# A change to a kernel

A Trainium2 kernel in raw Bass. Each change is traced through the code before it is run; then its result is given, and at the end why.

## The inputs

The reference program's inputs, by name, type and shape:

~~~text
L0_attn_x: float32 [2, 1024, 128]
L0_attn_Wq: float32 [128, 128]
L0_attn_bq: float32 [128]
L0_attn_Wk: float32 [128, 128]
L0_attn_bk: float32 [128]
L0_attn_Wv: float32 [128, 128]
L0_attn_bv: float32 [128]
L0_ffn_router_w: float32 [8, 128]
L0_ffn_w1: float32 [8, 128, 512]
L0_ffn_b1: float32 [8, 512]
L0_ffn_w2: float32 [8, 512, 128]
L0_ffn_b2: float32 [8, 128]
L0_c: float32 [2, 128]
L0_wmod: float32 [128, 768]
L1_attn_Wq: float32 [128, 1024]
L1_attn_Wk: float32 [128, 1024]
L1_attn_Wv: float32 [128, 1024]
L1_attn_Wo: float32 [1024, 128]
L1_attn_rel_emb: float32 [32, 16]
L1_ffn_wi: float32 [512, 128]
L1_ffn_bi: float32 [512]
L1_ffn_wo: float32 [128, 512]
L1_ffn_bo: float32 [128]
L1_ffn_lora_A: float32 [8, 16, 128]
L1_ffn_lora_B: float32 [8, 512, 16]
L1_ffn_gate_w: float32 [8, 128]
L1_ffn_gate_b: float32 [8]
L1_c: float32 [2, 128]
L1_wmod: float32 [128, 768]
~~~

## The kernel

This version passes the check below. Parts that the changes do not touch are left out, as marked.

~~~python
from contextlib import ExitStack
import numpy as np
import concourse.bass as bass
from concourse import mybir
F32 = mybir.dt.float32
F32R = mybir.dt.float32r
BF16 = mybir.dt.bfloat16
U32 = mybir.dt.uint32
I32 = mybir.dt.int32
ALU = mybir.AluOpType
ACT = mybir.ActivationFunctionType
AX = mybir.AxisListType
P = 128
B, S, D = 2, 1024, 128
TB = S // P
NT = B * TB
E = 8
F = 512
FC = F // P
N = B * S
CAP = -(-3 * N // (2 * E))
# ... lines 22 to 26 left out
EPS = 1e-5
# ... lines 28 to 49 left out
def build(nc, rel_hot, L0_attn_x, L0_attn_Wq, L0_attn_bq, L0_attn_Wk, L0_attn_bk, L0_attn_Wv, L0_attn_bv,
# ... lines 51 to 54 left out
    with ExitStack() as ctx:
# ... lines 56 to 64 left out
        with nc.sbuf_tensor("rows_mod", [P, NT, D], F32) as rows_mod:
            pass
        masked = sb("masked", [P, 2, 2, 512], F32R)
        with nc.sbuf_tensor("arena", [P, 8 * N], F32) as arena:
# ... lines 69 to 75 left out
        mod = sb("mod", [P, 2, B, 4, D])
        modc = sb("modc", [P, 2, 4, B])
        bst = sb("bst", [P, NT, 6])
        mv = sb("mv", [P, NT, 2])
# ... lines 80 to 83 left out
        with nc.sbuf_tensor("first", [P, 4, S], F32) as first:
            pass
        qk0 = sb("qk0", [P, 4, S], F32R)
        with nc.sbuf_tensor("probsT", [P, 2, 2, TB, P], F32) as probsT:
# ... lines 88 to 100 left out
        st = sb("st", [P, 8, NT])
        iota8 = st[:, 1, 0:E]
# ... lines 103 to 110 left out
        before = part(arena, 15876, 64).bitcast(BF16)
        ones = part(arena, 15940, 64).bitcast(BF16)
        hot1b = part(arena, 16004, 68).bitcast(BF16).rearrange("p (t e) -> p t e", e=E)
# ... lines 114 to 116 left out
        iota_c = part(arena, 16120, E)
# ... lines 118 to 137 left out
        tmp1 = tmp[:, 0:NT, :]
        rows0 = first[:, 0:2, :].rearrange("p a (t d) -> p (a t) d", d=D)
# ... lines 140 to 144 left out
        rt = V1[:, 1, 1:7, :].rearrange("p a (t e) -> p a t e", e=E)
        routers = (rt, V1[:, 0, 1:7, :].rearrange("p a (t e) -> p a t e", e=E))
# ... lines 147 to 150 left out
        zero_rows = part(arena, 11264, E * CAP)
        SC = [ps("SC0", 2 * 512), ps("SC1", 2 * 512)]
        PTW = ps("PT", 2 * 512)
        PT = [PTW[:, 0:512], PTW[:, 512:1024]]
# ... lines 155 to 157 left out
        four = [PT[0], PT[1], CX[:, :], MI[:, :]]
        vec_banks = [PT[0], SC[0][:, 0:512], PT[1], SC[1][:, 0:512]]
        four_sc = [SC[0][:, 0:512], SC[0][:, 512:1024], SC[1][:, 0:512], SC[1][:, 512:1024]]
        sems = {}
        def ev(name):
            if name not in sems:
                sems[name] = ctx.enter_context(nc.semaphore("s_" + name))
            return sems[name]
        C_B1, C_BQ, C_BK, C_BI, C_C, C_RW, C_GW, NROWS = 0, 32, 33, 34, 38, 42, 50, 58
        C_BQS = 58
        WI, LA, WO, LB = 0, 4, 5, 9
        def y_bank(k, t):
            return (MI if k == 3 and t >= 2 else CX)[:, t * P:(t + 1) * P]
        def bc_rows(ap, n):
# ... lines 172 to 177 stand in the diff
            return 2 * (k // 2) + 1 - k % 2
# ... lines 179 to 185 stand in the diff
        fill_banks = [PT[0], PT[1], four_sc[3], CX[:, :], MI[:, :], four_sc[1],
                      PT[1], four_sc[1], four_sc[3], four_sc[2], PT[1], four_sc[1]]
        order0 = list(range(TB)) + list(range(NT - 1, TB - 1, -1))
        issued0 = (0, 1, 3, 4, 2, 5, 6, 7, 8, 9, 10, 11)
# ... lines 190 to 196 left out
        def load_weights(sp, p):
            for n, w in enumerate((L1_attn_Wq, L1_attn_Wk, L1_attn_Wv)):
                sp.dma_start(wpair[:, p % 2, n, :], w[:, bass.ts(p, P)]).then_inc(ev("ld_pair"), 16)
# ... lines 200 to 204 left out
        def slots_of(u):
            return {1: second_slots, 2: third_slots}.get(u, chunk_slots)
# ... lines 207 to 221 left out
        def rows_bank(n, k):
            if n == 3 and k >= 2:
                return (MI[:, :], PT[1])[k - 2]
            if n == 2 and k >= 2:
                return MI[:, :]
            if n == 0:
                return four_sc[(0, 1, 1, 3)[k]]
            if n == 1:
                return four_sc[(3, 1, 0, 2)[k]]
            return four_sc[k]
# ... lines 232 to 248 left out
        def dve_chunk(dve, u, c):
# ... lines 250 to 254 left out
            dve.scalar_tensor_tensor(out=qk[u % 2][:, k + 1, q * CK:(q + 1) * CK], in0=chunk_bank(u, c),
                                     scalar=-1.0 if kind == "q" else 1.0,
                                     in1=qk[u % 2][:, k, q * CK:(q + 1) * CK].bitcast(F32),
                                     op0=ALU.mult, op1=ALU.subtract).then_inc(ev("low_out"), 1)
        def pool_chunk(pool, u, c):
# ... lines 260 to 269 left out
            pool.tensor_tensor(qk[u % 2][:, k + 1, at], raw_qk[:, c % 2, :], qk[u % 2][:, k, at].bitcast(F32),
                               ALU.subtract).then_inc(ev("low_out"), 1)
        def pe_chunk(pe, u, c):
# ... lines 273 to 276 left out
            if c == 0 and u == 1:
                pe.wait_ge(ev("hT_ready"), 12)
# ... lines 279 to 301 left out
        def pe_scores(pe, n):
# ... lines 303 to 307 left out
            if n == 0:
                pe.wait_ge(ev("hT_ready"), 10)
# ... lines 310 to 406 left out
        def act_turned_half(act, n):
# ... lines 408 to 410 left out
            act.copy(turned_out(n, 1)[:, 1, :, :], PT[1][:, :].rearrange("p (t q) -> p t q", t=TB)).then_inc(ev("ptB_half"), 1)
# ... lines 412 to 442 left out
        def dve_biased(dve, n, hd):
# ... lines 444 to 450 left out
            dve.tensor_tensor_reduce(soft[:, n % RING, hd, :], SC[hd][:, :], strips[:, u // B % 2, hd, i * P:i * P + S], 1.0, 3.4e38,
                                     ALU.add, ALU.min, nmax[:, j:j + 1]).then_inc(ev("nmax_done"), 1)
        def dve_turned(dve, n):
# ... lines 454 to 456 left out
            dve.tensor_copy(turned_out(n, 1)[:, 0, :, :], PT[0][:, :].rearrange("p (t q) -> p t q", t=TB)).then_inc(ev("ptB_out"), 1)
        def dve_wo(dve, g):
# ... lines 459 to 461 left out
            for hd, bank in ((1, MI[:, 0:2 * P]), (0, CX[:, 2 * P:4 * P])):
                dve.wait_ge(ev("woA_full" if hd == 0 else "woB_full"), g + 1)
                dve.tensor_tensor(wo_out[:, g % 2, hd, :, :], bank.rearrange("p (t d) -> p t d", d=D),
                                  bc_rows(rinv[:, hd, 2 * g % 8:2 * g % 8 + 2], D),
                                  ALU.mult).then_inc(ev("woA_out" if hd == 0 else "woB_out"), 1)
        def dve_slot(dve, n):
# ... lines 468 to 472 left out
            if n >= 4 and n % 2 == 0:
                g = (n - 4) // 2
                dve.wait_ge(ev("exp_done"), 4 * g + 4)
                if g >= 4:
# ... lines 477 to 483 stand in the diff
                        ins.then_inc(ev("h_ready"), 1)
            if 0 <= n < TILES:
                dve_turned(dve, n)
        def pool_add(pool, g):
# ... lines 488 to 490 left out
            pool.tensor_tensor(x[:, t0:t0 + 2, :], x[:, t0:t0 + 2, :], wo_out[:, g % 2, 1, :, :], ALU.add).then_inc(ev("x_half"), 1)
            pool.wait_ge(ev("x_half"), g + 1)
            pool.wait_ge(ev("woA_out"), g + 1)
            pool.tensor_tensor(x[:, t0:t0 + 2, :], x[:, t0:t0 + 2, :], wo_out[:, g % 2, 0, :, :], ALU.add).then_inc(ev("x_added"), 1)
# ... lines 495 to 502 left out
        def _(sp):
            sp.dma_start(x[:, tiles(0), :], L0_attn_x[0].rearrange("(t p) d -> p t d", p=P)).then_inc(ev("ld_x0"), 16)
# ... lines 505 to 515 left out
            sp.dma_start(x[:, tiles(1), :], L0_attn_x[1].rearrange("(t p) d -> p t d", p=P)).then_inc(ev("ld_x1"), 16)
# ... lines 517 to 525 left out
            sp.dma_start(slots_in[0:E * CAP, :].rearrange("(p r) d -> p (r d)", p=P), zero_rows).then_inc(ev("slots_zeroed"), 16)
# ... lines 527 to 530 left out
            sp.wait_ge(ev("scattered"), 16 * NT)
            for e in range(E):
                sp.dma_start(slot_rows[:, e * CT:(e + 1) * CT, :],
                             slots_in[e * CAP:(e + 1) * CAP, :].rearrange("(t p) d -> p t d", p=P)).then_inc(ev("slots_loaded%d" % e), 16)
            sp.wait_ge(ev("pv0"), NT)
            sp.wait_ge(ev("scores0"), NT)
# ... lines 537 to 565 left out
        def _(pool):
            steps = [0]
            def link(ins):
                steps[0] += 1
                ins.then_inc(ev("pool_step"), 1)
                pool.wait_ge(ev("pool_step"), steps[0])
            link(pool.memset(ident[:, :], 0.0))
            pool.affine_select(out=ident[:, :], in_=ident[:, :], compare_op=ALU.not_equal, fill=1.0, base=0,
                               pattern=[[-1, P]], channel_multiplier=1).then_inc(ev("consts"), 1)
            link(pool.memset(mask0, 0.0))
            pool.affine_select(out=mask0[:, S - P:S], in_=mask0[:, S - P:S], compare_op=ALU.is_ge, fill=FAR, base=0,
                               pattern=[[-1, P]], channel_multiplier=1).then_inc(ev("consts"), 1)
            link(pool.memset(before, 1.0))
            pool.affine_select(out=before, in_=before, compare_op=ALU.is_gt, fill=0.0, base=0,
                               pattern=[[1, P]], channel_multiplier=-1).then_inc(ev("consts"), 1)
            pool.memset(hot1b[:, 0, :], 0.0).then_inc(ev("consts"), 1)
            pool.memset(ones, 1.0).then_inc(ev("consts"), 1)
            pool.iota(iota8, [[1, E]], base=-E, channel_multiplier=0,
                      allow_small_or_imprecise_dtypes=True).then_inc(ev("consts"), 1)
            pool.iota(iota_n, [[P, NT]], base=E * CAP, channel_multiplier=1,
                      allow_small_or_imprecise_dtypes=True).then_inc(ev("consts"), 1)
            pool.iota(iota_c, [[CAP, E]], base=0, channel_multiplier=0,
                      allow_small_or_imprecise_dtypes=True).then_inc(ev("consts"), 1)
            pool.memset(zero_rows, 0.0).then_inc(ev("zeros"), 1)
            def gate(layer, m, scratch):
                g = mod[:, layer, :, m, :]
                up, down, pos = [scratch[:, 2 * k:2 * k + 2, :] for k in range(3)]
                pool.tensor_scalar(pos, g, 0.0, None, ALU.is_ge)
                pool.tensor_scalar(up, g, 0.25, None, ALU.max)
                link(pool.tensor_scalar(down, g, -0.25, None, ALU.min))
                link(pool.tensor_tensor(up, up, down, ALU.subtract))
                link(pool.tensor_tensor(up, up, pos, ALU.mult))
                link(pool.tensor_tensor(g, up, down, ALU.add))
            def inverse_roots(some):
                var, half, y, t = st[:, 2, some], st[:, 3, some], st[:, 5, some], st[:, 4, some]
                link(pool.tensor_scalar(y.bitcast(I32), var.bitcast(I32), -0.5, 1597463007.0, ALU.mult, ALU.add))
                link(pool.tensor_scalar(half, var, -0.5, None, ALU.mult))
                for k in range(3):
                    link(pool.tensor_tensor(t, y, y, ALU.mult))
                    link(pool.tensor_tensor(t, t, half, ALU.mult))
                    link(pool.tensor_scalar(t, t, 1.5, None, ALU.add))
                    ins = pool.tensor_tensor(y, y, t, ALU.mult)
                    if k < 2:
                        link(ins)
                ins.then_inc(ev("inverse_ready"), 1)
            def scatter(b):
                pool.wait_ge(ev("slot_numbers"), b + 1)
# ... lines 613 to 620 stand in the diff
            pool.tensor_tensor(bvg, bc_tiles(bvb, B), mod[:, 0, :, 0, :], ALU.mult).then_inc(ev("gate0_folded"), 1)
            gate(0, 3, rows_mod)
            link(pool.tensor_scalar(mod[:, 0, :, 2, :], mod[:, 0, :, 2, :], 1.0, None, ALU.add))
            pool.sem_inc(ev("mod0_ready"), 1)
            pool.wait_ge(ev("var_ready"), batches_until(1, 0))
            inverse_roots(tiles(0))
# ... lines 627 to 632 stand in the diff
            scatter(1)
            pool.wait_ge(ev("mod_copied"), 4)
            gate(1, 0, tmp[:, 24:30, :])
            pool.wait_ge(ev("ld_wo"), 16)
            for b in range(B):
                pool.tensor_tensor(wog[:, b, :, :], woall[:, :, :], bc_tiles(mod[:, 1, b, 0, :], PAIRS), ALU.mult).then_inc(ev("wog_ready"), 1)
            gate(1, 3, tmp[:, 24:30, :])
            pool.sem_inc(ev("mod1_ready"), 1)
# ... lines 641 to 646 left out
            pool.wait_ge(ev("h_ready"), 10)
            gather(1)
            for q in (2, 3):
                rows_in = tmp1[:, quarter(q), :]
                pool.wait_ge(ev("gathered%d" % q), 16 * 4)
                link(pool.tensor_tensor(rows_in, rows_in, bc_rows(st[:, 7, quarter(q)], D), ALU.mult))
                link(pool.tensor_tensor(rows_in, rows_in, bc_tiles(mod[:, 0, 1, 3, :], 4), ALU.mult))
                pool.tensor_tensor(x[:, quarter(q), :], x[:, quarter(q), :], rows_in, ALU.add).then_inc(ev("x_gathered"), 1)
            pool.wait_ge(ev("var_ready"), batches_until(2, 1))
            inverse_roots(tiles(1))
            def split_weights(w):
# ... lines 658 to 660 left out
                pool.tensor_tensor(w_parts[:, w, 1, :], full, w_parts[:, w, 0, :].bitcast(F32),
                                   ALU.subtract).then_inc(ev("ffn_w_split"), 1)
            def split_rows(k):
                pool.wait_ge(ev("hT_ready"), 12 + k + 1)
                at = slice(k * 512, (k + 1) * 512)
                link(pool.tensor_copy(h_ffn[0][:, at], hT[:, at]))
                pool.tensor_tensor(h_ffn[1][:, at], hT[:, at], h_ffn[0][:, at].bitcast(F32),
                                   ALU.subtract).then_inc(ev("ffn_h_split"), 1)
            def gate_weights():
                pool.wait_ge(ev("wT_ready"), 3)
                for b in range(B):
                    g = mod[:, 1, b, 3, :]
                    link(pool.tensor_tensor(bo_gated[:, b, :], bob, g, ALU.mult))
                    pool.tensor_tensor(bo_gated[:, b, :], bo_gated[:, b, :], bo_gated[:, b, :], ALU.add)
                    pool.tensor_tensor(wo_gated[:, b, :, :], wT[:, WO:WO + FC, :], bc_tiles(g, FC), ALU.mult).then_inc(ev("wo_gated"), 1)
            for n in range(-2, TILES + 4):
# ... lines 677 to 681 left out
                if n == TILES - 4:
                    pool.wait_ge(ev("var_ready"), batches_until(3, 0))
                    inverse_roots(tiles(0))
                if n == TILES - 2:
                    pool.wait_ge(ev("h_ready"), 14)
# ... lines 687 to 692 left out
        def _(act):
# ... lines 694 to 699 left out
            def norm_out(n, batches=(0, 1), halves=(0, 1)):
                layer, m = n // 2, 2 * (n % 2)
                if n == 0:
                    act.wait_ge(ev("modc_ready"), 2)
# ... lines 704 to 710 stand in the diff
                    act.activation(dst, rows_bank(n, k), ACT.Identity,
                                   scale=modc[:, layer, m + 1, k // 2:k // 2 + 1],
                                   bias=modc[:, layer, m, k // 2:k // 2 + 1]).then_inc(ev("hT_ready"), 1)
            def mod_out(layer):
                for b in range(B):
                    act.wait_ge(ev("mod_full"), 2 * layer + b + 1)
                    act.copy(mod[:, layer, b, :, :].rearrange("p m d -> p (m d)"),
                             four_sc[(2, 3, 1, 3)[2 * layer + b]]).then_inc(ev("mod_copied"), 1)
            def fills_out(b):
                for f, (kind, fb, half) in enumerate(fills0):
# ... lines 721 to 723 left out
                    dst = (q0T if kind == "q" else k0T)[:, b * S + half * 512:b * S + half * 512 + 512]
# ... lines 725 to 734 left out
            def turned0(j):
                act.wait_ge(ev("pt0_full"), j + 1)
                if j >= 4:
                    act.wait_ge(ev("pv0"), j - 3)
                at = (j % 4) * TB
                act.copy(tmp[:, at:at + width0(j) // P, :].rearrange("p k q -> p (k q)"),
                         PTW[:, 0:width0(j)]).then_inc(ev("pt0_out"), 1)
            norm_out(0, (0,), (0,))
            mod_out(0)
            norm_out(0, (0,), (1,))
            act.wait_ge(ev("bq_scaled"), 1)
# ... lines 746 to 757 stand in the diff
                    exp0(i)
                if i >= 5:
                    turned0(i - 2)
                if i == 14:
                    norm_out(1, (0,))
            def vec_out(k):
                act.wait_ge(ev("vec_full"), k + 1)
                act.mul(vec_sb[:, k * 512:(k + 1) * 512], vec_banks[k][0:H, :], -1.0).then_inc(ev("vec_ready"), 1)
            def exp_logits0(b):
# ... lines 767 to 774 stand in the diff
            vec_out(3)
            mod_out(1)
            for e in range(E):
                for c in range(FC):
# ... lines 779 to 781 left out
                    act.activation(gelu[:, e % 2, c, 0:CAP], four_sc[c][:, 0:CAP], ACT.Gelu,
                                   bias=cols[:, e * FC + c:e * FC + c + 1]).then_inc(ev("gelu_out"), 1)
            for k in range(2):
                act.wait_ge(ev("var_quarter"), k + 1)
                act.activation(st[:, 3, quarter(k)], st[:, 2, quarter(k)], ACT.Sqrt).then_inc(ev("root_quarter"), 1)
                if k == 0:
                    norm_out(2, (0,), (0,))
# ... lines 789 to 791 left out
            norm_out(2, (0,), (1,))
# ... lines 793 to 803 left out
            norm_out(2, (1,), (0,))
# ... lines 805 to 808 left out
            norm_out(2, (1,), (1,))
# ... lines 810 to 816 left out
            norm_out(3, (0,))
# ... lines 818 to 827 left out
            def relu_out(k, j):
                for c in range(FC):
# ... lines 830 to 833 left out
                    act.activation(act_r[:, j, c, :], four_sc[n % 4], ACT.Relu,
                                   bias=cols[:, C_BI + c:C_BI + c + 1]).then_inc(ev("relu_out"), 1)
            router_exp(2, tiles(0))
# ... lines 837 to 842 left out
            norm_out(3, (1,))
            relu_out(1, 1)
            router_exp(3, tiles(1))
# ... lines 846 to 850 left out
        def _(dve):
            steps = [0]
            def link(ins):
                steps[0] += 1
# ... lines 855 to 865 stand in the diff
                        dve.wait_ge(ev("ld_x%d" % b), 16)
                    if n == 3:
                        dve.wait_ge(ev("x_added"), GROUPS - 4 + 4 * b)
                    for t in range(b * TB, b * TB + TB):
                        ins = dve.bn_stats(bst[:, t, :], x[:, t, :])
                    link(ins)
                    norm_variance(n, b)
            def inverse_roots(some):
                var, half, y, t = st[:, 2, some], st[:, 3, some], st[:, 5, some], st[:, 4, some]
                link(ts(y.bitcast(I32), var.bitcast(I32), -0.5, 1597463007.0, ALU.mult, ALU.add))
                link(ts(half, var, -0.5, None, ALU.mult))
                for _ in range(3):
                    link(tt(t, y, y, ALU.mult))
                    link(tt(t, t, half, ALU.mult))
                    link(dve.scalar_tensor_tensor(out=y, in0=t, scalar=1.5, in1=y, op0=ALU.add, op1=ALU.mult))
            def rows_out(some, h=h):
                for t in range(some.start, some.stop):
                    ins = ts(h[:, t, :], x[:, t, :], mv[:, t, 0:1], st[:, 5, t:t + 1], ALU.subtract, ALU.mult)
                    if t % 4 == 3:
                        ins.then_inc(ev("h_ready"), 1)
            def silu():
                dve.wait_ge(ev("silu_exp"), 1)
                link(ts(siluT, siluT, 1.0, None, ALU.add))
                link(dve.reciprocal(siluT, siluT))
                tt(siluT, siluT, cols[:, C_C:C_C + 4], ALU.mult).then_inc(ev("silu_ready"), 1)
                ts(cols[:, C_BQS:C_BQS + 1], cols[:, C_BQ:C_BQ + 1], -QK_SCALE, None, ALU.mult).then_inc(ev("bq_scaled"), 1)
            def mod_columns(layer):
# ... lines 893 to 895 left out
                ts(modc[:, layer, 1:4:2, :], view[:, 1:4:2, :], 1.0, None, ALU.add).then_inc(ev("modc_ready"), 1)
            def values0(f):
                kind, b, half = fills0[f]
                t0 = b * TB + 4 * half
                dve.wait_ge(ev("gate0_folded"), 1)
                dve.wait_ge(ev("proj0_full"), issued0.index(f) + 1)
                tt(v0[:, t0:t0 + 4, :], fill_banks[f].rearrange("p (t d) -> p t d", d=D), bc_tiles(bvg[:, b, :], 4),
                   ALU.add).then_inc(ev("v0_out"), 1)
            def biased0(i):
# ... lines 905 to 908 left out
                dve.tensor_tensor_reduce(exps0[i % 4][:, 0:w], scores_bank0(i)[:, 0:w], mask0[:, S - w:S], 1.0, 3.4e38,
                                         ALU.add, ALU.min, nmax[:, i % 4:i % 4 + 1]).then_inc(ev("nmax0"), 1)
            def added0(j):
                t = order0[j]
                dve.wait_ge(ev("exp0"), j + 1)
                link(dve.reciprocal(rinv[:, 0, j % 8:j % 8 + 1], rsum[:, 0, j % 8:j % 8 + 1]))
                dve.wait_ge(ev("pv0"), j + 1)
                dve.scalar_tensor_tensor(out=x[:, t, :], in0=CX0[j % 2], scalar=rinv[:, 0, j % 8:j % 8 + 1], in1=x[:, t, :],
                                         op0=ALU.mult, op1=ALU.add).then_inc(ev("att0_out"), 1)
# ... lines 918 to 938 stand in the diff
                dve.wait_ge(ev("logits_full"), b + 1)
                link(red(st[:, 7, some], lg, AX.X, ALU.max))
                link(tt(rt[:, 0, some, :], lg, bc_rows(st[:, 7, some], E), ALU.subtract))
                dve.sem_inc(ev("logits_shifted"), 1)
# ... lines 943 to 953 stand in the diff
                dve.wait_ge(ev("ranks_full"), b + 1)
                link(tt(rt[:, 1, some, :], rt[:, 2, some, :], ranks, ALU.mult))
                link(red(st[:, 4, some], rt[:, 1, some, :], AX.X, ALU.add))
                tt(st[:, 3, some], st[:, 4, some], st[:, 5, some], ALU.is_le)
                link(tt(st[:, 6, some], st[:, 4, some], iota_n[:, some], ALU.subtract))
                link(tt(st[:, 6, some], st[:, 6, some], st[:, 3, some], ALU.mult))
                tt(slot_s[:, some], st[:, 6, some], iota_n[:, some], ALU.add).then_inc(ev("slot_numbers"), 1)
                tt(slot_g[:, some], st[:, 4, some], st[:, 5, some], ALU.min).then_inc(ev("gather_numbers"), 1)
            def slot_weights(b):
                some = tiles(b)
                dve.wait_ge(ev("router_exp"), b + 1)
                link(red(st[:, 6, some], rt[:, 3, some, :], AX.X, ALU.add))
                link(dve.reciprocal(st[:, 6, some], st[:, 6, some]))
# ... lines 967 to 978 stand in the diff
            added0(1)
            values0(8)
            values0(11)
            for i in range(4, NT):
# ... lines 983 to 992 stand in the diff
            stats0(NT - 4)
            router_choice(0)
            added0(NT - 3)
            stats0(NT - 3)
            added0(NT - 2)
            stats0(NT - 2)
# ... lines 999 to 1007 stand in the diff
            tt(rows_mod[:, tiles(1), :], rows_mod[:, tiles(1), :], bc_tiles(mod[:, 0, 1, 1, :], TB), ALU.add).then_inc(ev("rows_mod_ready"), 1)
            router_choice(1)
            slot_places(1)
            for b in range(B):
# ... lines 1012 to 1015 left out
            def norm_scaled(some):
                root, var = st[:, 3, some], st[:, 2, some]
                link(dve.reciprocal(st[:, 4, some], root))
                link(tt(st[:, 4, some], st[:, 4, some], var, ALU.mult))
                link(tt(st[:, 4, some], st[:, 4, some], root, ALU.add))
                link(ts(st[:, 4, some], st[:, 4, some], 0.5, None, ALU.mult))
                link(dve.reciprocal(st[:, 5, some], st[:, 4, some]))
                for t in range(some.start, some.stop):
                    ins = ts(h[:, t, :], x[:, t, :], mv[:, t, 0:1], st[:, 5, t:t + 1], ALU.subtract, ALU.mult)
                    if t % 4 == 3:
                        ins.then_inc(ev("h_ready"), 1)
            def router_shift(step, some, lg):
                r = routers[1]
                dve.wait_ge(ev("logits_full"), step + 1)
                dve.wait_ge(ev("ld_ffn"), 16 * 9)
                link(tt(r[:, 0, some, :], lg, bc_tiles(gbb, some.stop - some.start), ALU.add))
                link(red(st[:, 7, some], r[:, 0, some, :], AX.X, ALU.max))
                tt(r[:, 0, some, :], r[:, 0, some, :], bc_rows(st[:, 7, some], E), ALU.subtract).then_inc(ev("logits_shifted"), 1)
            def router_probs(step, some):
                r = routers[1]
                dve.wait_ge(ev("router_exp"), step + 1)
                link(red(st[:, 6, some], r[:, 1, some, :], AX.X, ALU.add))
                link(dve.reciprocal(st[:, 6, some], st[:, 6, some]))
                link(tt(r[:, 0, some, :], r[:, 1, some, :], bc_rows(st[:, 6, some], E), ALU.mult))
            def first_max(r, some, best, hot):
                n = some.stop - some.start
                link(red(st[:, best, some], r[:, 0, some, :], AX.X, ALU.max))
                link(tt(r[:, 1, some, :], r[:, 0, some, :], bc_rows(st[:, best, some], E), ALU.is_equal))
                link(tt(r[:, 1, some, :], r[:, 1, some, :], bc_tiles(iota8, n), ALU.mult))
                link(red(st[:, 6, some], r[:, 1, some, :], AX.X, ALU.min))
                link(tt(r[:, hot, some, :], bc_tiles(iota8, n), bc_rows(st[:, 6, some], E), ALU.is_equal))
            def router_choices(some):
                r = routers[1]
                first_max(r, some, 7, 2)
                link(dve.scalar_tensor_tensor(out=r[:, 0, some, :], in0=r[:, 2, some, :], scalar=-2.0, in1=r[:, 0, some, :],
                                              op0=ALU.mult, op1=ALU.add))
                first_max(r, some, 5, 3)
                tt(r[:, 3, some, :], r[:, 3, some, :], r[:, 2, some, :], ALU.subtract)
                link(tt(st[:, 7, some], st[:, 7, some], st[:, 5, some], ALU.add))
            def slots_out_of_bank(e):
                dve.wait_ge(ev("slots_turned"), e + 1)
                dve.tensor_copy(slotT[:, e * CAP:(e + 1) * CAP], (CX, MI)[e % 2][:, 0:CAP]).then_inc(ev("slotT_ready"), 1)
            for e in range(2):
                slots_out_of_bank(e)
            for e in range(E):
# ... lines 1061 to 1063 left out
                tt(slot_rows[:, e * CT:(e + 1) * CT, :], PT[e % 2][:, 0:CAP].rearrange("p (t d) -> p t d", d=D),
                   bc_tiles(b2b[:, e, :], CT), ALU.add).then_inc(ev("expert_out"), 1)
            def scaled_tile(t):
                dve.wait_ge(ev("gathered_tile%d" % t), 16)
                return dve.scalar_tensor_tensor(out=tmp1[:, t, :], in0=tmp1[:, t, :], scalar=st[:, 7, t:t + 1],
                                                in1=mod[:, 0, t // TB, 3, :], op0=ALU.mult, op1=ALU.mult)
            def added_tiles(a, b):
                link(tt(x[:, a:b, :], x[:, a:b, :], tmp1[:, a:b, :], ALU.add))
# ... lines 1072 to 1074 left out
                for t in range(a, b):
                    ins = dve.bn_aggr(mv[:, t, :], bst[:, t, :])
                link(ins)
            def quarter_variance(q):
                ts(st[:, 2, quarter(q)], mv[:, quarter(q), 1], EPS, None, ALU.add).then_inc(ev("var_quarter"), 1)
                dve.wait_ge(ev("var_quarter"), q + 1)
            def quarter_rows(q):
                dve.wait_ge(ev("root_quarter"), q + 1)
                norm_scaled(quarter(q))
# ... lines 1084 to 1104 left out
                link(ins)
            dve_slot(dve, -1)
            dve_slot(dve, 0)
            stats_gathered(2)
            dve_slot(dve, 1)
# ... lines 1110 to 1116 stand in the diff
            def spread(k):
                for j in range(2):
                    dve.tensor_copy(hot_wide[:, j, :, :].rearrange("p t (e r) -> p t e r", e=E),
                                    routers[1][:, 2 + j, 4 * k:4 * k + 4, :].unsqueeze(3).to_broadcast([P, 4, E, R])).then_inc(ev("hot_wide"), 1)
            def low_masked(k):
                dve.wait_ge(ev("low_ready"), k + 1)
                tt(lowrank[:, 1, :], MI[:, :], lowrank[:, 0, :].bitcast(F32), ALU.subtract).then_inc(ev("low_split"), 1)
                dve.wait_ge(ev("low_split"), k + 1)
                for j in range(2):
# ... lines 1126 to 1128 left out
                    tt(masked[:, j, 0, :], PT[j][:, :], lowrank[:, 0, :].bitcast(F32), ALU.mult)
                    tt(masked[:, j, 1, :], PT[j][:, :], lowrank[:, 1, :].bitcast(F32), ALU.mult).then_inc(ev("masked"), 1)
            def hidden_sums(k):
                for c in range(FC):
                    dve.wait_ge(ev("relu_out"), 8 * k + FC + c + 1)
                    tt(act_r[:, 0, c, :], act_r[:, 0, c, :], act_r[:, 1, c, :], ALU.add).then_inc(ev("hidden_sum"), 1)
            def x_biased(k):
                dve.wait_ge(ev("wo_gated"), k // 2 + 1)
                for t in range(4 * k, 4 * k + 4):
                    ins = dve.scalar_tensor_tensor(out=x[:, t, :], in0=bo_gated[:, k // 2, :], scalar=st[:, 7, t:t + 1],
                                                   in1=x[:, t, :], op0=ALU.mult, op1=ALU.add)
                link(ins)
            def y_added(k):
                dve.wait_ge(ev("y_full"), k + 1)
                for t in range(4):
                    at = 4 * k + t
                    ins = dve.scalar_tensor_tensor(out=x[:, at, :], in0=y_bank(k, t), scalar=st[:, 7, at:at + 1],
                                                   in1=x[:, at, :], op0=ALU.mult, op1=ALU.add)
                ins.then_inc(ev("y_ready"), 1)
            for n in range(4, TILES + 4):
# ... lines 1149 to 1153 left out
                if n == TILES - 4:
# ... lines 1155 to 1157 left out
                    norm_variance(3, 0)
                if n == TILES - 1:
                    router_shift(2, tiles(0), router_logits(SC[1], TB))
                if n == TILES + 1:
                    router_probs(2, tiles(0))
# ... lines 1163 to 1169 left out
            dve.wait_ge(ev("var_ready"), batches_until(3, 1))
            low_masked(1)
            inverse_roots(tiles(1))
            rows_out(tiles(1))
# ... lines 1174 to 1176 left out
            router_shift(3, tiles(1), router_logits(MI, TB))
            router_probs(3, tiles(1))
            router_choices(tiles(1))
# ... lines 1180 to 1192 left out
        def _(pe):
            mm = pe.matmul
            def keep_clock(bank, n):
                for _ in range(n):
                    mm(bank[:, 0:P], ident[:, :], ident[:, :], start=True, stop=True)
            pe.wait_ge(ev("consts"), 1)
            keep_clock(PT[0], 6)
            pe.wait_ge(ev("ld_rows"), 16 * 8)
            pe.transpose(MI[:, 0:NROWS], rows[0:NROWS, :], ident[0:NROWS, 0:NROWS]).then_inc(ev("rows_turned"), 1)
            keep_clock(PT[0], 3)
# ... lines 1203 to 1211 left out
            def mod_vectors(layer):
                for b in range(B):
                    mm(four_sc[(2, 3, 1, 3)[2 * layer + b]], siluT[:, 2 * layer + b:2 * layer + b + 1].to_broadcast([P, P]),
                       wmod[layer][:, 2 * D:6 * D], start=True, stop=True).then_inc(ev("mod_full"), 1)
            pe.wait_ge(ev("silu_ready"), 1)
# ... lines 1217 to 1228 stand in the diff
            turn_rows(0, 1)
            def fill(f):
                kind, b, half = fills0[f]
                at = b * S + half * 512
                pe.wait_ge(ev("hT_ready"), 2 * b + half + 1)
                if f == 2:
                    pe.wait_ge(ev("mod_copied"), 2)
                if f == 8:
                    pe.wait_ge(ev("hT_ready"), 4)
                if f == 6:
                    pe.wait_ge(ev("qk0_out"), 2)
                if f == 9:
                    pe.wait_ge(ev("nmax0"), 3)
                if f >= 10:
                    pe.wait_ge(ev("qk0_out"), f - 5)
                if kind == "v":
                    pe.wait_ge(ev("gate0_folded"), 1)
                    for t in range(4):
                        ins = mm(fill_banks[f][:, t * P:(t + 1) * P], hT[:, at + t * P:at + (t + 1) * P], w0v[:, b, :],
                                 start=True, stop=True)
                else:
                    ins = mm(fill_banks[f], w0T[:, "qk".index(kind), :], hT[:, at:at + 512], start=True, stop=True)
                ins.then_inc(ev("proj0_full"), 1)
            def scores0(i):
                t = order0[i]
                b, w = t // TB, width0(i)
                if i == 0:
                    pe.wait_ge(ev("mod_copied"), 2)
# ... lines 1257 to 1270 left out
            def turn0(j):
                pe.wait_ge(ev("exp0"), j + 1)
                if j >= 1:
                    pe.wait_ge(ev("pt0_out"), j)
                for t in range(width0(j) // P):
                    ins = pe.transpose(PTW[:, t * P:(t + 1) * P], exps0[j % 4][:, t * P:(t + 1) * P], ident[:, :])
                ins.then_inc(ev("pt0_full"), 1)
            def context0(j):
# ... lines 1279 to 1282 left out
                else:
                    pe.wait_ge(ev("att0_out"), j - 1)
                n = width0(j) // P
                for t in range(n):
# ... lines 1287 to 1301 stand in the diff
                    pe.wait_ge(ev("consts"), 8)
                    pe.wait_ge(ev("base_ready"), 1)
                    pe.wait_ge(ev("hot_ready"), 1)
                else:
                    pe.wait_ge(ev("att0_out"), NT)
                mm(bank, ones, base_b.unsqueeze(1).to_broadcast([P, TB, E]), start=True, stop=False, skip_group_check=True)
                for t in range(b * TB + TB):
                    if t == TB + 1:
                        pe.wait_ge(ev("hot_ready"), 2)
                    at = max(t - b * TB, 0)
                    mm(bank[:, at * E:], ones, hot1b[:, t:t + 1, :].to_broadcast([P, TB - at, E]),
                       start=False, stop=False, skip_group_check=True)
                ins = mm(bank, before, hot1b[:, b * TB + 1:b * TB + TB + 1, :].rearrange("p t e -> p (t e)"), start=False, stop=True,
                         skip_group_check=True)
                ins.then_inc(ev("ranks_full"), 1)
            for f in (0, 1, 3, 4):
                fill(f)
# ... lines 1319 to 1333 stand in the diff
            for i in range(4, NT + 3):
                if i < NT:
                    scores0(i)
                if 5 <= i < NT + 2:
                    turn0(i - 2)
                if i >= 5:
                    context0(i - 3)
                if i == 13:
                    turn_rows(1, 0)
                    turn_rows(1, 1)
                if i == 15:
                    logits0(0)
                if i == 17:
                    ranks0(0)
            def bias_columns(k):
# ... lines 1349 to 1362 stand in the diff
            bias_columns(3)
            pe.wait_ge(ev("ld_wmod1"), 16)
            pe.wait_ge(ev("hot_ready"), 2)
            pe.wait_ge(ev("logits_shifted"), 2)
# ... lines 1367 to 1369 left out
            keep_clock(PT[0], 30)
            pe.wait_ge(ev("scattered"), 16 * NT)
# ... lines 1372 to 1384 left out
            pe.wait_ge(ev("mod_copied"), 4)
            pe.wait_ge(ev("vec_ready"), 4)
            for e in range(E + 1):
                if e < E:
                    pe.wait_ge(ev("slotT_ready"), e + 1)
                    for c in range(FC):
                        if e >= 1:
                            pe.wait_ge(ev("gelu_out"), (e - 1) * FC + c + 1)
                        mm(four_sc[c][:, 0:CAP], w1[:, e, c * P:(c + 1) * P], slotT[:, e * CAP:(e + 1) * CAP],
# ... lines 1394 to 1396 left out
                if e >= 1:
# ... lines 1398 to 1401 left out
                    for t in range(CT):
                        for c in range(FC):
                            ins = mm(PT[d % 2][:, t * P:(t + 1) * P], gelu[:, d % 2, c, t * P:(t + 1) * P], w2[:, d, c, :],
# ... lines 1405 to 1407 left out
            turn_rows(2, 0)
            pe.wait_ge(ev("hT_ready"), 9)
# ... lines 1410 to 1413 left out
            pe.wait_ge(ev("hT_ready"), 10)
# ... lines 1415 to 1428 left out
            pe.wait_ge(ev("hT_ready"), 11)
# ... lines 1430 to 1440 left out
            def router_logits(b, bank):
                pe.wait_ge(ev("hT_ready"), 12 + 2 * b + 2)
# ... lines 1443 to 1445 left out
                ins.then_inc(ev("logits_full"), 1)
# ... lines 1447 to 1551 left out
~~~

## The check

Each version is built for the chip and then run in the instruction-level simulator with its race detector on. The run must end, and the outputs must be finite and agree with the reference within bounds. A version can fail by a data race, a semaphore race, a deadlock, NaN or inf, wrong values, a read of memory that it has not written, or a refusal by the build. The simulator fills memory that was never written with NaN and refuses most reads of bytes that still belong to an earlier tile.

## Change 1, to the kernel above

~~~diff
--- before.py
+++ after.py
@@ -172,6 +172,8 @@
             return ap.unsqueeze(2).to_broadcast([ap.shape[0], ap.shape[1], n])
         def bc_tiles(ap, n):
             return ap.unsqueeze(1).to_broadcast([ap.shape[0], n, ap.shape[1]])
+        def turned_place(n, k):
+            return {(1, 2): 3, (1, 3): 2}.get((n, k), k)
         def gathered_sem(t):
             return "gathered_tile%d" % t if t < TB else "gathered%d" % (t // 4)
         def reversed_block(k):
@@ -179,7 +181,7 @@
         def quarter(k):
             return slice(4 * k, 4 * k + 4)
         def batches_until(n, b):
-            return 2 * n + b + (1 if (n, b) < (2, 0) else 0)
+            return 2 * n + b + 1
         def tiles(b):
             return slice(b * TB, (b + 1) * TB)
         fills0 = [(kind, b, half) for b in range(B) for half in range(2) for kind in "qkv"]
@@ -477,7 +479,7 @@
                     dve.wait_ge(ev("woA_out"), g - 3)
                 dve.reciprocal(rinv[:, :, 2 * g % 8:2 * g % 8 + 2], rsum[:, :, 2 * g % 8:2 * g % 8 + 2]).then_inc(ev("rinv_done"), 1)
             if n == TILES - 2:
-                dve.wait_ge(ev("inverse_ready"), 3)
+                dve.wait_ge(ev("inverse_ready"), 4)
                 for t in range(TB):
                     ins = dve.tensor_scalar(h[:, t, :], x[:, t, :], mv[:, t, 0:1], st[:, 5, t:t + 1], ALU.subtract, ALU.mult)
                     if t % 4 == 3:
@@ -613,8 +615,7 @@
                 for t in range(b * TB, b * TB + TB):
                     pool.indirect_dma_start(slots_in, bass.IndirectOffsetOnAxis(ap=slot_s[:, t:t + 1], axis=0),
                                             rows_mod[:, t, :], None).then_inc(ev("scattered"), 16)
-            pool.wait_ge(ev("mod_copied"), 2)
-            gate(0, 0, rows_mod)
+            pool.wait_ge(ev("gate0_ready"), 1)
             pool.wait_ge(ev("w0T_ready"), 1)
             pool.wait_ge(ev("ld_bv"), 16)
             pool.tensor_tensor(w0v, bc_tiles(w0T[:, 2, :], B), mod[:, 0, :, 0, :], ALU.mult)
@@ -627,6 +628,12 @@
             pool.wait_ge(ev("h_ready"), 6)
             link(pool.tensor_tensor(rows_mod[:, tiles(0), :], rows0[:, tiles(0), :], bc_tiles(mod[:, 0, 0, 2, :], TB), ALU.mult))
             link(pool.tensor_tensor(rows_mod[:, tiles(0), :], rows_mod[:, tiles(0), :], bc_tiles(mod[:, 0, 0, 1, :], TB), ALU.add))
+            pool.wait_ge(ev("var_ready"), batches_until(1, 1))
+            inverse_roots(quarter(3))
+            pool.wait_ge(ev("inverse_ready"), 2)
+            for t in range(12, NT):
+                ins = pool.tensor_scalar(rows0[:, t, :], x[:, t, :], mv[:, t, 0:1], st[:, 5, t:t + 1], ALU.subtract, ALU.mult)
+            ins.then_inc(ev("rows_early"), 1)
             pool.wait_ge(ev("slots_zeroed"), 16)
             scatter(0)
             pool.wait_ge(ev("rows_mod_ready"), 1)
@@ -704,7 +711,7 @@
                 if n == 2:
                     act.wait_ge(ev("modc_ready"), 4)
                 for k in [2 * b + half for b in batches for half in halves]:
-                    act.wait_ge(ev("h_turned"), 4 * n + k + 1)
+                    act.wait_ge(ev("h_turned"), 4 * n + turned_place(n, k) + 1)
                     dst = hT[:, k * 512:(k + 1) * 512]
                     if n == 2:
                         dst = bass.AP(hT, reversed_block(k) * 512 + 511, [[N, P], [-1, 512]])
@@ -746,12 +753,12 @@
             fills_out(0)
             exp0(0)
             exp0(1)
+            turned0(0)
             exp0(2)
-            turned0(0)
+            turned0(1)
+            norm_out(0, (1,))
             exp0(3)
-            turned0(1)
             turned0(2)
-            norm_out(0, (1,))
             fills_out(1)
             for i in range(4, NT + 2):
                 if i < NT:
@@ -767,8 +774,9 @@
                 act.wait_ge(ev("logits_shifted"), b + 1)
                 act.activation(rt[:, 3, tiles(b), :], rt[:, 0, tiles(b), :], ACT.Exp).then_inc(ev("router_exp"), 1)
             vec_out(0)
+            norm_out(1, (1,), (1,))
             vec_out(1)
-            norm_out(1, (1,))
+            norm_out(1, (1,), (0,))
             exp_logits0(0)
             exp_logits0(1)
             vec_out(2)
@@ -855,11 +863,13 @@
                 ins.then_inc(ev("dve_step"), 1)
                 dve.wait_ge(ev("dve_step"), steps[0])
             tt, ts, red = dve.tensor_tensor, dve.tensor_scalar, dve.tensor_reduce
-            def norm_variance(n, b):
-                for t in range(b * TB, b * TB + TB):
+            def variance_of(some):
+                for t in range(some.start, some.stop):
                     ins = dve.bn_aggr(mv[:, t, :], bst[:, t, :])
                 link(ins)
-                ts(st[:, 2, tiles(b)], mv[:, tiles(b), 1], EPS, None, ALU.add).then_inc(ev("var_ready"), 1)
+                ts(st[:, 2, some], mv[:, some, 1], EPS, None, ALU.add).then_inc(ev("var_ready"), 1)
+            def norm_variance(n, b):
+                variance_of(tiles(b))
             def norm_stats(n, batches=(0, 1)):
                 for b in batches:
                     if n == 0:
@@ -918,21 +928,29 @@
             def stats0(j):
                 dve.wait_ge(ev("att0_out"), j + 1)
                 ins = dve.bn_stats(bst[:, order0[j], :], x[:, order0[j], :])
-                if j % TB == TB - 1:
+                if j in (7, 11, 15):
                     link(ins)
-                    norm_variance(1, j // TB)
+                    variance_of((tiles(0), quarter(3), quarter(2))[(j - 7) // 4])
             norm_stats(0, (0,))
             silu()
             dve.wait_ge(ev("var_ready"), 1)
             inverse_roots(tiles(0))
+            rows_out(quarter(0), rows0)
             mod_columns(0)
-            rows_out(quarter(0), rows0)
             rows_out(quarter(1), rows0)
             norm_stats(0, (1,))
             dve.wait_ge(ev("var_ready"), 2)
             inverse_roots(tiles(1))
             dve.wait_ge(ev("consts"), 8)
             ts(base_b, iota_c, 1.0 / P, None, ALU.mult).then_inc(ev("base_ready"), 1)
+            def first_gate():
+                g, up, down = mod[:, 0, :, 0, :], rows_mod[:, 0:2, :], rows_mod[:, 2:4, :]
+                dve.wait_ge(ev("mod_copied"), 2)
+                link(ts(down, g, -0.25, None, ALU.min))
+                link(dve.scalar_tensor_tensor(out=up, in0=g, scalar=0.25, in1=down, op0=ALU.max, op1=ALU.subtract))
+                link(dve.scalar_tensor_tensor(out=up, in0=g, scalar=0.0, in1=up, op0=ALU.is_ge, op1=ALU.mult))
+                tt(g, up, down, ALU.add).then_inc(ev("gate0_ready"), 1)
+            first_gate()
             def router_choice(b):
                 some = tiles(b)
                 lg = router_logits((PT[1], MI)[b], TB)
@@ -943,11 +961,10 @@
                 link(dve.scalar_tensor_tensor(out=rt[:, 1, some, :], in0=rt[:, 0, some, :], scalar=0.0, in1=bc_tiles(iota8, TB),
                                               op0=ALU.is_equal, op1=ALU.mult))
                 link(red(st[:, 6, some], rt[:, 1, some, :], AX.X, ALU.min))
-                link(tt(rt[:, 2, some, :], bc_tiles(iota8, TB), bc_rows(st[:, 6, some], E), ALU.is_equal))
-                dve.tensor_copy(hot1b[:, b * TB + 1:b * TB + TB + 1, :], rt[:, 2, some, :]).then_inc(ev("hot_ready"), 1)
-                link(tt(rt[:, 1, some, :], rt[:, 2, some, :], bc_tiles(iota_c, TB), ALU.mult))
-                link(red(st[:, 5, some], rt[:, 1, some, :], AX.X, ALU.add))
-                link(ts(st[:, 5, some], st[:, 5, some], float(CAP - 1), None, ALU.add))
+                tt(hot1b[:, b * TB + 1:b * TB + TB + 1, :], bc_tiles(iota8, TB), bc_rows(st[:, 6, some], E),
+                   ALU.is_equal).then_inc(ev("hot_ready"), 1)
+                tt(rt[:, 2, some, :], bc_tiles(iota8, TB), bc_rows(st[:, 6, some], E), ALU.is_equal)
+                link(ts(st[:, 5, some], st[:, 6, some], float(CAP), float(E * CAP + CAP - 1), ALU.mult, ALU.add))
             def slot_places(b):
                 some = tiles(b)
                 ranks = ((PT[1][:, 64:128], CX[:, 0:64])[b]).rearrange("p (t e) -> p t e", e=E)
@@ -967,12 +984,12 @@
                 link(tt(st[:, 7, some], st[:, 6, some], st[:, 3, some], ALU.mult))
             def router_logits(bank, n):
                 return bank[:, 0:n * E].rearrange("p (t e) -> p t e", e=E)
+            rows_out(quarter(2), rows0)
             biased0(0)
             biased0(1)
+            rows_out(quarter(3), rows0)
             biased0(2)
-            rows_out(quarter(2), rows0)
             biased0(3)
-            rows_out(quarter(3), rows0)
             values0(2)
             values0(5)
             added0(0)
@@ -983,10 +1000,12 @@
                 biased0(i)
                 if i >= 5:
                     added0(i - 3)
-                if i != 11:
+                if i not in (11, 15):
                     stats0(i - 4)
                 if i == 10:
                     stats0(7)
+                if i == 14:
+                    stats0(11)
                 if i == 12:
                     dve.wait_ge(ev("inverse_ready"), 1)
                     rows_out(tiles(0), rows0)
@@ -999,9 +1018,11 @@
             slot_places(0)
             added0(NT - 1)
             stats0(NT - 1)
-            dve.wait_ge(ev("var_ready"), batches_until(1, 1))
-            inverse_roots(tiles(1))
-            rows_out(tiles(1), rows0)
+            dve.wait_ge(ev("var_ready"), batches_until(1, 2))
+            inverse_roots(quarter(2))
+            rows_out(quarter(2), rows0)
+            dve.wait_ge(ev("rows_early"), 1)
+            dve.sem_inc(ev("h_ready"), 1)
             dve.wait_ge(ev("h_ready"), 8)
             dve.wait_ge(ev("mod0_ready"), 1)
             link(tt(rows_mod[:, tiles(1), :], rows0[:, tiles(1), :], bc_tiles(mod[:, 0, 1, 2, :], TB), ALU.mult))
@@ -1110,7 +1131,7 @@
             stats_gathered(3)
             norm_variance(2, 1)
             dve_slot(dve, 2)
-            dve.wait_ge(ev("inverse_ready"), 2)
+            dve.wait_ge(ev("inverse_ready"), 3)
             rows_out(quarter(2))
             dve_slot(dve, 3)
             rows_out(quarter(3))
@@ -1217,12 +1238,14 @@
             pe.wait_ge(ev("ld_wmod"), 16)
             mod_columns(0)
             def turn_rows(n, k):
-                pe.wait_ge(ev("h_ready"), 4 * n + k + 1)
+                if (n, k) == (1, 3):
+                    pe.wait_ge(ev("rows_early"), 1)
+                else:
+                    pe.wait_ge(ev("h_ready"), 4 * n + k + 1)
                 rows_in = rows0 if n < 2 else h
                 for t in range(4):
                     ins = pe.transpose(rows_bank(n, k)[:, t * P:(t + 1) * P], rows_in[:, 4 * k + t, :], ident[:, :])
                 ins.then_inc(ev("h_turned"), 1)
-            keep_clock(PT[0], 4)
             pe.wait_ge(ev("w0T_ready"), 1)
             turn_rows(0, 0)
             mod_vectors(0)
@@ -1287,15 +1310,18 @@
                     ins = mm(CX0[j % 2], tmp[:, (j % 4) * TB + t, :], v0[:, order0[j] // TB * TB + t, :],
                              start=(t == 0), stop=(t == n - 1))
                 ins.then_inc(ev("pv0"), 1)
-            def logits0(b):
+            def logits0(b, half=None):
                 bank = (PT[1], MI)[b]
-                pe.wait_ge(ev("hT_ready"), 4 + 2 * b + 2)
-                if b == 0:
+                pe.wait_ge(ev("hT_ready"), {None: 6, 1: 7, 0: 8}[half])
+                if half is None:
                     pe.wait_ge(ev("pt0_out"), 12)
-                for t in range(TB):
+                if half == 1:
+                    pe.wait_ge(ev("att0_out"), NT)
+                for t in range(TB) if half is None else range(4 * half, 4 * half + 4):
                     at = (b * TB + t) * P
                     ins = mm(bank[:, t * E:(t + 1) * E], hT[:, at:at + P], cols[:, C_RW:C_RW + E], start=True, stop=True)
-                ins.then_inc(ev("logits_full"), 1)
+                if half != 1:
+                    ins.then_inc(ev("logits_full"), 1)
             def ranks0(b):
                 bank = (PT[1][:, 64:128], CX[:, 0:64])[b]
                 if b == 0:
@@ -1319,15 +1345,15 @@
             for i in range(3):
                 scores0(i)
             turn0(0)
+            fill(2)
             scores0(3)
+            fill(5)
             turn0(1)
-            fill(2)
-            fill(5)
             context0(0)
-            turn0(2)
             pe.wait_ge(ev("v0_out"), 2)
             turn_rows(0, 2)
             turn_rows(0, 3)
+            turn0(2)
             context0(1)
             for f in range(6, 12):
                 fill(f)
@@ -1349,14 +1375,14 @@
                 mm(vec_banks[k][0:H, :], rel_sb, hot_sb[:, k * 512:(k + 1) * 512], start=True, stop=True).then_inc(ev("vec_full"), 1)
             pe.wait_ge(ev("ld_rel"), 32)
             bias_columns(0)
+            turn_rows(1, 3)
             bias_columns(1)
-            keep_clock(four_sc[3], 16)
+            logits0(1, 1)
+            keep_clock(four_sc[3], 6)
             pe.wait_ge(ev("vec_ready"), 2)
             turn_rows(1, 2)
-            keep_clock(four_sc[3], 5)
-            turn_rows(1, 3)
             keep_clock(four_sc[3], 6)
-            logits0(1)
+            logits0(1, 0)
             ranks0(1)
             pe.wait_ge(ev("slot_numbers"), 1)
             bias_columns(2)
~~~

### Trace

1. Hunks in order.
- `turned_place` swaps places 2 and 3 for norm 1.
- `batches_until` becomes 2n+b+1.
- `inverse_ready` constants go 3→4 and 2→3.
- Pool's first gate becomes a wait on `gate0_ready`. Pool also gains `inverse_roots(quarter(3))` and writes to `rows0` tiles 12-15, signalling `rows_early`.
- ACT: `h_turned` index, the order of `turned0`/`exp0`/`norm_out(0,(1,))`, and a split `norm_out(1,(1,))`.
- DVE: `variance_of`, the `stats0` schedule, `first_gate` in `rows_mod[:,0:4]`, `router_choice` arithmetic, `rows_out` order, and a tail with `sem_inc(h_ready)`.
- PE: `turn_rows` wait, dropped clock matmuls, split `logits0`, moved `fill(2)`, `fill(5)`, `turn0(2)`, and a reordered tail.

2. `var_ready` counts. Norm 0 gives 1, 2. `stats0(7)`, `(11)`, `(15)` give 3, 4, 5 with `(j-7)//4` = 0, 1, 2. `order0` is 0..7, 15..8, so j=8..11 are tiles 15..12 (quarter 3) and j=12..15 are quarter 2. Waits (1,0)=3, (1,1)=4, (1,2)=5 match. Norm 2 batch 1 is the 6th, and (2,1)=6. Norm 3 gives 7 and 8, matching (3,0) and (3,1).

3. `inverse_ready`: Pool calls are tiles(0), quarter(3), tiles(1) of norm 2, tiles(0) of norm 3, counting 1 to 4. Waits of 1, 2, 3, 4 agree.

4. `stats0` schedule. i=4 runs 0; i=10 runs 6 and 7; i=11 none; i=12 runs 8; i=14 runs 10 and 11; i=15 none; afterwards 12..15. `stats0(11)` needs `att0_out` 12, and `added0(11)` stands earlier in trip 14. No self-wait remains.

5. `first_gate`. g is [128,2,128], as are `up` and `down`. down=min(g,-.25); up=max(g,.25)-down; up*=(g>=0); g=up+down, the same function as Pool's `gate`. Dependent steps are linked. Pool starts `gate(0, 3, rows_mod)` on the same scratch only after `gate0_ready`, which sits on the last reader. The removed `mod_copied` wait is carried by DVE's own wait of 2. ACT reaches `mod_out(0)` needing `modc_ready` and `h_turned` 1, both fed by DVE work before the gate, so no cycle forms there.

6. `router_choice`. st6 is e-8 because iota8 has base -E. The new st5 is (e-8)*384+8*384+383 = 384e+383, equal to the old sum. `hot1b` and `rt[:,2]` read the linked st6, and the final link follows both. Values close.

7. Early reorder, could it deadlock? PE: scores 0-2, `turn0(0)`, `fill(2)`, `scores0(3)`, `fill(5)`, `turn0(1)`, `context0(0)`, rows 2 and 3, `turn0(2)`. ACT: exp 0, 1, turned 0, exp 2, turned 1, norm. `turned0(1)` needs `pt0_full` 2, which needs `exp0` 2 and `pt0_out` 1, both earlier on ACT. `norm_out(0,(1,))` needs turns 3 and 4, gated by `v0_out` 2. DVE reaches `values0(5)` after `biased0(3)`, whose scores PE has issued. `turn0(2)` needs `exp0` 3, also earlier on ACT. No cycle is found.

8. Banks there. `fill(2)` uses four_sc[3], drained by `mod_copied` 2. `fill(5)` uses four_sc[1], drained by `hT_ready` 2. The body of `scores_bank0` is left out. The first four scores are at most one bank wide if widths grow by 128, but their exact banks cannot be settled from the printed lines. Rows 2 and 3 enter four_sc[1] and [3] after `v0_out` 2.

9. PE tail. `turn_rows(1,3)` writes four_sc[2]. PE has already waited `exp0` 16 in `turn0(15)`, so score reads should be over. `turn_rows(1,2)` writes four_sc[0], which `bias_columns(1)` used, after `vec_ready` 2. `h_turned` is 7 for k=3 and 8 for k=2, as `turned_place` says. ACT then raises `hT_ready` to 7 for k=3 and 8 for k=2, matching the two halves of `logits0`. Half 1 writes MI after `att0_out` 16. ACT interleaves `vec_out(0)`, k=3, `vec_out(1)`, k=2, which is PE's order. No hang.

10. Pool's writes to `rows0` tiles 12-15: the old readers, PE's norm-0 turns, precede `pv0`, `att0_out` and `var_ready` 4. Pool's st columns 12-15 are disjoint from DVE's quarter 2, and `router_choice(1)` comes after DVE waits `rows_early`. PE's early reader also waits `rows_early`. Ordered.

11. `h_ready` at the DVE tail. Norm 0 raises 4, and `rows_out(tiles(0), rows0)` raises 5 and 6. Then `rows_out(quarter(2), rows0)` attaches one increment to tile 11's `ts`, followed by `dve.wait_ge(ev("rows_early"), 1)` and `dve.sem_inc(ev("h_ready"), 1)`. PE's `turn_rows(1,2)` waits for 4+2+1 = 7. Can the bare increment supply the 7? The wait between them names Pool's semaphore, which may be set long before, and no `link` follows tile 11. The Trainium skill's PSUM page says a sequencer-only semaphore operation waits only for dispatch of earlier engine instructions, not their completion. So the `sem_inc` can land while tiles 8-11 are still in the Vector pipeline. PE would then transpose `rows0[:, 8:12, :]` before it is written.

12. Does a later line close it? `dve.wait_ge(ev("h_ready"), 8)` needs both increments but protects DVE alone; PE waits for 7. PE's preceding `vec_ready` 2 concerns ACT. The other printed bare increments, on `mod0_ready`, `mod1_ready` and `logits_shifted`, all follow a linked instruction, so each has a completed producer. This one does not. The suspicion stands.

13. Weighing. Counts, arithmetic, banks as far as printed, and queue order all hold. The one opening is the value 7 of `h_ready`, reachable by either tile 11's completion or the sequencer increment. The forecast is a semaphore race at PE's wait for norm 1 quarter 2, with a data race on `rows0` behind it. The remaining doubt is whether the checker orders a bare increment behind earlier work on its own engine.

Verdict before the run: it fails with a semaphore race (chance of passing: 42 in 100).

### Result

The version failed with a semaphore race.

~~~text
SemaphoreRace: PE (I-6514) waits for semaphore $145 s_h_ready >= 7, which can be met by DVE (I-3880) (incremented it to 7) and also by DVE (I-3882) (incremented it to 8): on hardware the wait may pass after either.
~~~

## Trying a fix

Step 11 found it. I-3880 is the increment on tile 11's `ts` in `rows_out(quarter(2), rows0)`; I-3882 is the bare `dve.sem_inc(ev("h_ready"), 1)`. PE's I-6514 is the wait for 7 in `turn_rows(1, 2)`. The repair tried here holds I-3882 behind I-3880.

~~~diff
--- before.py
+++ after.py
@@ -1023,4 +1023,5 @@
             rows_out(quarter(2), rows0)
             dve.wait_ge(ev("rows_early"), 1)
+            dve.wait_ge(ev("h_ready"), 7)
             dve.sem_inc(ev("h_ready"), 1)
             dve.wait_ge(ev("h_ready"), 8)
~~~

Before the bare increment only six earlier increments and tile 11's can raise `h_ready`, so DVE's wait for 7 needs tile 11 finished. The bare one then always makes 8 and comes after what PE's wait counted. Totals stay unchanged, and the wait depends on nothing but earlier DVE work, so it adds no deadlock. The remaining risk is a second fault that this one hid, in the left-out bank choices or the reordered tail. Chance of passing: 85 in 100.

The patched version passed the check.

The passing run confirms that holding the bare increment behind tile 11's removes the race and that the wait adds no deadlock; the patched version was not run on a chip. The patch cures the fault and keeps the whole change. It gives up only the freedom to issue the bare increment before tile 11 is complete, and `dve.wait_ge(ev("h_ready"), 8)` asked for that completion directly afterwards. The change's other hunks were tested only together.

## Why change 1 failed

The deciding rule is in the message: a wait must not be met by different unordered increments. The Trainium skill's PSUM page gives the cause on hardware, as step 11 says. A chip could be harmed too: PE could transpose tile 11, perhaps more of 8 to 11, before it is written (not run).

Before change 1, `rows_out(tiles(1), rows0)` supplied both 7 and 8 from `ts` instructions of one FIFO engine.

The trace in hindsight. Step 11 decided it: the `rows_early` wait does not order tile 11's `ts` before the bare increment. Step 12 rightly ruled out `dve.wait_ge(ev("h_ready"), 8)`, which stands after the increment and guards DVE alone. Step 8 left the banks of `scores_bank0` open because those lines are left out; the patched version keeps that order and passed, so the simulator raised nothing there. The doubt in step 13, whether the checker orders a bare increment behind earlier work of its own engine, is settled by the message: it does not. The data race on `rows0` that step 13 places behind the fault rests on the same missing order, which the wait for 7 supplies; no run reported it separately.

To carry over. When an increment carried by an engine instruction is replaced by a bare `sem_inc` on the same semaphore, look for a consumer that waits for the lower value. If there is one, the bare increment must be ordered after the increments that this wait counts, for example by a wait on its own engine as here, or after the consumer's wait itself.
